# A change to a kernel

A Trainium2 kernel in raw Bass. Each change is traced through the code before it is run; then its result is given, and at the end why.

## The inputs

From the reference program:

~~~python
kernel_name = 'mk_decoder_preln_d2_seqx_r4_3b2358'
~~~

The reference program's inputs, by name, type and shape:

~~~text
x: float32 [16, 112, 512]
ctx_2048: float32 [16, 375, 512]
mask_BxSx4224_bf0: bool [16, 112, 1056]
L0_attn_weight_qkv: float32 [768, 512]
L0_attn_weight_proj: float32 [512, 512]
L0_xattn_ln_w: float32 [512]
L0_xattn_ln_b: float32 [512]
L0_xattn_wq: float32 [2048, 512]
L0_xattn_wq_scale: float32 []
L0_xattn_q_in_scale: float32 [512]
L0_xattn_wqx: float32 [2048, 512]
L0_xattn_wqx_scale: float32 []
L0_xattn_qx_in_scale: float32 [512]
L0_xattn_wk: float32 [1024, 512]
L0_xattn_wk_scale: float32 []
L0_xattn_k_in_scale: float32 [512]
L0_xattn_wv: float32 [1024, 512]
L0_xattn_wv_scale: float32 []
L0_xattn_v_in_scale: float32 [512]
L0_xattn_w_kv_x: float32 [2048, 512]
L0_xattn_qln_w: float32 [128]
L0_xattn_qln_b: float32 [128]
L0_xattn_kln_w: float32 [128]
L0_xattn_kln_b: float32 [128]
L0_xattn_qxln_w: float32 [128]
L0_xattn_qxln_b: float32 [128]
L0_xattn_kxln_w: float32 [128]
L0_xattn_kxln_b: float32 [128]
L0_xattn_wproj: float32 [512, 4096]
L0_xattn_proj_w_scale: float32 []
L0_xattn_proj_in_scale: float32 []
L0_xattn_proj_smooth: float32 [4096]
L0_ffn_gate_w: float32 [512, 8]
L0_ffn_w1: float32 [8, 512, 448]
L0_ffn_w2: float32 [8, 448, 512]
L0_ffn_w3: float32 [8, 512, 448]
L0_ffn_sw1: float32 [512, 448]
L0_ffn_sw2: float32 [448, 512]
L0_ffn_sw3: float32 [512, 448]
L0_ffn_expert_bias: float32 [8]
L1_attn_Wq: float32 [512, 512]
L1_attn_bq: float32 [512]
L1_attn_Wk: float32 [512, 512]
L1_attn_bk: float32 [512]
L1_attn_Wv: float32 [512, 512]
L1_attn_bv: float32 [512]
L1_attn_Wo: float32 [512, 512]
L1_attn_bo: float32 [512]
L1_xattn_wq: float32 [512, 512]
L1_xattn_wk: float32 [512, 512]
L1_xattn_wv: float32 [512, 512]
L1_xattn_wo: float32 [512, 512]
L1_ffn_W_up: float32 [2048, 512]
L1_ffn_W_gate: float32 [2048, 512]
L1_ffn_W_down: float32 [512, 2048]
~~~

## The kernel

This version passes the check below. Parts that the changes do not touch are left out, as marked.

~~~python
from contextlib import ExitStack
import itertools
import concourse.bass as bass
from concourse import mybir
from concourse.alu_op_type import AluOpType as ALU
F32 = mybir.dt.float32
F32R = mybir.dt.float32r
BF16 = mybir.dt.bfloat16
U16 = mybir.dt.uint16
I32 = mybir.dt.int32
ACT = mybir.ActivationFunctionType
AX = mybir.AxisListType
P = 128
B = 16
S = 112
D = 512
DC = D // P
# ... lines 18 to 20 left out
def wait(eng, sem, value):
    if isinstance(value, int) and value <= 0:
        return
    eng.wait_ge(sem, value)
# ... lines 25 to 31 left out
        mm = pe.matmul(out, a, b, start=first and n == 0, stop=last and n == len(pairs) - 1)
# ... lines 33 to 56 left out
        self.cleared = []
        self.banks = ctx.enter_context(nc.psum_tensor("bank", [P, 8, 512], F32))
        self.ps = [self.banks[:, i, :] for i in range(8)]
        self.ident = self.sb(ctx, "ident", [P, P], F32)
        self.half = self.sb(ctx, "minus_half", [P, 32], F32)
        self.eps = self.sb(ctx, "eps", [P, 32], F32)
        self.mean_var = self.sb(ctx, "mean_var", [P, B, 2], F32)
        self.rstd = self.sb(ctx, "rstd", [P, B], F32)
    def sb(self, ctx, name, shape, dt):
        return ctx.enter_context(self.nc.sbuf_tensor(name, shape, dt))
# ... lines 67 to 74 left out
        self.cleared = []
# ... lines 76 to 96 left out
def grouped_attention(k, x, following, raw, zT, mask, yrow, ahead):
    nc, ps = k.nc, k.ps
    T, GROUP = S, 4
    wq, wk, wv, wo = following.parts()
    bias_cols, bias_o = following.bias_cols, following.bias_o
    scale = 32.0 ** -0.5
# ... lines 103 to 108 left out
    with ExitStack() as ctx:
        def sb(n, shape, dt=F32):
            return k.sb(ctx, f"a1_{n}", shape, dt)
# ... lines 112 to 115 left out
        prob = sb("prob", [T, 2, 4, 4, T])
        probT = sb("probT", [T, 4, 4, T])
# ... lines 118 to 127 left out
        def tiled(bank):
            return ps[bank][:, 0:4 * T].rearrange("p (c t) -> p c t", t=T)
# ... lines 130 to 237 left out
        def _(act):
# ... lines 239 to 244 left out
            def take_unit(n):
# ... lines 246 to 248 left out
                act.activation(out[:, g % 2, m, :], ps[unit_bank(n)][:, 0:GROUP * T], ACT.Identity, scale=by,
                               bias=bias_cols[:, col:col + 1]).then_inc(s["unit_taken"], 1)
# ... lines 251 to 253 left out
            def exponential(t, r):
                act.wait_ge(s["minus_max"], 4 * t + r + 1)
                for c in range(4):
                    op = act.activation(prob[:, t % 2, r, c, :], prob[:, t % 2, r, c, :], ACT.Exp,
                                        bias=neg_max[:, r, c:c + 1], accum_out=total[:, r, c:c + 1])
                op.then_inc(s["exp_done"], 1)
# ... lines 260 to 262 left out
            def out_high(t):
                act.wait_ge(s["outT_in_psum"], t + 1)
                act.activation(oT[0][:], tiled(7), ACT.Copy).then_inc(s["out_high"], 1)
# ... lines 266 to 306 left out
        def _(dve):
            def normalise(b):
                wait(dve, s["zT_in_psum"], b - 1)
                if b >= READY:
                    dve.wait_ge(s["first_rooted"], 1 if b < 8 else 2 if b < LATE else 3)
                dve.tensor_scalar(z[:, b % 2], x[:, b, :], k.mean_var[0:T, b, 0:1], k.rstd[0:T, b:b + 1],
                                  ALU.subtract, ALU.mult).then_inc(s["z_ready"], 1)
# ... lines 314 to 334 left out
            def z_low(b):
                dve.wait_ge(s["z_high"], b + 1)
                high = zT[0][:, b // GROUP % 2, :, of_batch(b)]
                dve.tensor_tensor(zT[1][:, b // GROUP % 2, :, of_batch(b)], tiled(z_bank(b)), high.bitcast(F32),
                                  ALU.subtract).then_inc(s["z_low"], 1)
            def tops(t):
                dve.wait_ge(s["scores_in_psum"], t + 1)
                wait(dve, s["probsT_in_psum"], 4 * (t - 1))
                for r in range(4):
                    dve.tensor_tensor(prob[:, t % 2, r], tiled(r)[0:T], mask[:, None, :].to_broadcast([T, 4, T]),
                                      ALU.add).then_inc(s["scores_masked"], 1)
                    dve.wait_ge(s["scores_masked"], 4 * t + r + 1)
                    dve.tensor_reduce(neg_max[:, r], prob[:, t % 2, r], AX.X, ALU.max, negate=True)\
                        .then_inc(s["minus_max"], 1)
            def invert(t, r):
                dve.wait_ge(s["exp_done"], 4 * t + r + 2)
                wait(dve, s["probs_ready"], 4 * t)
                dve.reciprocal(inverse[:, r:r + 2], total[:, r:r + 2]).then_inc(s["inverse_ready"], 1)
            def out_low(t):
                dve.wait_ge(s["out_high"], t + 2)
                dve.tensor_tensor(oT[1][:], tiled(7), oT[0][:].bitcast(F32), ALU.subtract).then_inc(s["out_low"], 1)
            def add_out(t):
                dve.wait_ge(s["y_in_psum"], t + 2)
                dve.wait_ge(s["x_biased"], t + 1)
                dve.tensor_tensor(x[:, t, :], ps[6][0:T, :], x[:, t, :], ALU.add).then_inc(s["x_done"], 1)
# ... lines 360 to 458 left out
NT = S * B // P
QS, KS, VS, OS = (range(DC * i, DC * i + DC) for i in range(4))
# ... lines 461 to 473 left out
class HalfWeights:
# ... lines 475 to 481 left out
        self.scaled = [piece for piece in self.by_pool if self.scale_of(*piece) is not None]
# ... lines 483 to 499 left out
    def round_high(self, act, half, which):
        for i in which:
            raw, out, scale = piece_of(*self.raw, i), piece_of(*self.high, i), self.scale_of(half, i)
            act.wait_ge(self.k.weight_landed[i], 16 * (half + 1))
            if (half, i) in self.scaled:
                act.wait_ge(self.k.piece_scaled, self.scaled.index((half, i)) + 1)
                scale = None
            act.activation(out, raw, ACT.Copy, scale=1.0 if scale is None else scale).then_inc(self.k.piece_high, 1)
# ... lines 508 to 512 left out
    def low_by_dve(self, dve, half, which):
        for i in which:
            scale = self.scale_of(half, i)
# ... lines 516 to 525 left out
def normed_attention(k, name, rows, x1, inputs, io, phase, weights, arriving, products_of):
    nc, ps = k.nc, k.ps
    raw_scale, in_inverse, in_affine, smooth_inverse, proj_scale, head_ln = products_of
# ... lines 529 to 539 left out
    KT, KN = (1, S) if own else (3, KEYS // 3)
    NK = KT * KN
    H, GR = HALF_HEADS, HALF_HEADS // 2
    HS = 4 if own else 1
    NS = H // HS
    AHEAD = 2
    SLOTS = 2 if own else 3
    U = 2 + 2 * KT
    LU = 2 + KT
# ... lines 549 to 556 left out
    NV = 3 if own else 1
# ... lines 558 to 563 left out
    with ExitStack() as ctx:
        def sb(n, shape, dt=F32):
            return k.sb(ctx, f"{name}_{n}", shape, dt)
        xq = sb("xq", [P, NV, DC, P], F32R)
# ... lines 568 to 570 left out
        mv = sb("mv", [P, LU, 4, 2])
        ve = sb("ve", [P, LU, 4])
        rstd = sb("rstd", [P, LU, 4])
# ... lines 574 to 586 left out
        prob = sb("prob", [S, SLOTS, HS, NK])
        probT_rows = sb("probT", [P, 2, KT, 4 if own else 2, S])
        probT = probT_rows[0:KN]
        scaled = sb("scaled", [P, H, S])
        clipped = probT_rows[:, 0].rearrange("p j a t -> p (j a t)").bitcast(BF16).rearrange("p (h t) -> p h t", t=S) \
            if own else sb("clipped", [P, H, S], BF16)[:]
        magic = probT_rows[:, 1].rearrange("p j a t -> p (j a t)").bitcast(BF16).rearrange("p (h t) -> p h t", t=S) \
            if own else sb("magic", [P, H, S], BF16)[:]
# ... lines 595 to 782 left out
        def _(pe):
            def unit(b, n):
                bank = unit_bank(b, n)[0:unit_rows(n), :]
# ... lines 786 to 798 left out
                entry, last = next(((i, m) for i in range(b, max(b - 2, 0) - 1, -1) for m in reversed(range(U if i < b else n))
# ... lines 800 to 868 left out
            def turn_probs(b, t):
# ... lines 870 to 951 left out
        def _(act):
# ... lines 953 to 980 left out
            def take_turned(b):
                if b:
                    wait(act, s["spread_ready"], tiles(b))
                for n in range(2 * spread(b), 0 if own and spread(b) else TG):
# ... lines 985 to 990 left out
                    act.activation(out, ps[TBANK[n]][:, 0:out.shape[1]], ACT.Identity, scale=head_ln[:, at:at + 1],
                                   bias=head_ln[:, at + 1:at + 2]).then_inc(s["turned_ready"], 1)
            def exponential(b, t):
# ... lines 994 to 996 left out
                for i in range(HS):
                    h = HS * t + i
                    op = act.activation(prob[:, t % SLOTS, i, :], score_bank(t)[0:S, i * NK:(i + 1) * NK], ACT.Exp,
                                        bias=neg_max[:, h:h + 1], accum_out=total[:, h:h + 1])
# ... lines 1001 to 1072 left out
        def _(dve):
# ... lines 1074 to 1077 left out
            def measure(b, n):
                rows = unit_rows(n)
                dve.wait_ge(s["unit_in_psum"], unit_no(b, n))
                for h in range(4):
                    dve.bn_stats(stats[0:rows, n, h, :], unit_bank(b, n)[0:rows, h * P:(h + 1) * P]).then_inc(s["stat"], 1)
# ... lines 1083 to 1088 left out
            def normalise(b, n):
# ... lines 1090 to 1103 left out
            def invert(b, t):
                dve.wait_ge(s["exp_done"], NS * b + t + 1)
                dve.reciprocal(inverse[:, HS * t:HS * (t + 1)], total[:, HS * t:HS * (t + 1)]).then_inc(s["inverse"], 1)
# ... lines 1107 to 1152 left out
            def add_out(b):
                if b % GROUP == 0:
                    return
                dve.wait_ge(s["y_in_psum"], outs(b + 1))
                if own and b == 1:
                    dve.wait_ge(s["x_landed"], 16)
                tile = x[:, out_tile(b), :]
                dve.tensor_tensor(tile, ps[Y_BANK][:, :], tile, ALU.add).then_inc(s["x_done"], 1)
# ... lines 1161 to 1285 left out
SLOT = 128
SPARSE = (2 * TOKENS - EXPERTS) // SLOT + EXPERTS
SHARED = TOKENS // SLOT
LEAD = SHARED // 2 + 1
# ... lines 1290 to 1338 left out
def expert_layer(k, x, io, wt, raw, yrow, following):
    nc, ps = k.nc, k.ps
    E = EXPERTS
# ... lines 1342 to 1364 left out
    def spent(eng, n):
# ... lines 1366 to 1368 left out
        last = LEAD - 1 if j == 0 else LEAD - 1 + j
        eng.wait_ge(s[{"U": "up_in_psum", "G": "gate_in_psum", "D": "y_in_psum"}[part]], last + 1)
    with ExitStack() as ctx:
        def sb(n, shape, dt=F32):
            return k.sb(ctx, f"moe_{n}", shape, dt)
        zrow = sb("zrow", [P, ROWS, D])
        zT = sb("zT", [P, 2, 2, DC, SLOT], F32R)
# ... lines 1376 to 1383 left out
        bias = sb("bias", [S, E])
# ... lines 1385 to 1393 left out
        both = sb("both", [S, 8 + B, E])
        sums = [sb(f"sums{i}", [S, 8 + B, E]) for i in range(2)]
        before = sb("before", [S, S])
# ... lines 1397 to 1403 left out
        place = sb("place", [S, B, E])
# ... lines 1405 to 1697 left out
        def _(dve):
# ... lines 1699 to 1710 left out
            def normalise(b):
                dve.wait_ge(s["rooted"], b // 4 + 1)
                if b >= 8:
                    dve.wait_ge(s["rzT_in_psum"], b - 7)
                    dve.wait_ge(z_stored[b % 8], 16)
                dve.tensor_scalar(side[:, b % 8, :], x[:, b, :], k.mean_var[0:S, b, 0:1], k.rstd[0:S, b:b + 1],
                                  ALU.subtract, ALU.mult).then_inc(s["z_ready"], 1)
            def z_low(b):
                dve.wait_ge(s["z_high"], b + 1)
                dve.tensor_tensor(by_group(b // 4, 1)[:, :, b % 4, :],
                                  ps[b % 4][:, 0:DC * S].rearrange("p (c t) -> p c t", t=S),
                                  by_group(b // 4, 0)[:, :, b % 4, :].bitcast(F32), ALU.subtract).then_inc(s["z_low"], 1)
# ... lines 1723 to 1888 left out
def flat(t):
    return t[:].rearrange("p c n -> p (c n)")
# ... lines 1891 to 1906 left out
def wide_attention_layer(k, x, rows, io, stream, magnitudes):
    nc, ps = k.nc, k.ps
    JN, J = KEYS // 3, 3
    NK = KEYS + S
# ... lines 1911 to 1917 left out
    with ExitStack() as ctx:
        def sb(n, shape, dt=F32):
            return k.sb(ctx, f"wide_{n}", shape, dt)
        weights = [[sb(f"w{n}{i}", [P, DC, D], F32R) for i in range(2)] for n in "qkvo"]
        wq, wk, wv, wo = weights
        z = sb("z", [S, D])
        zT = [sb(f"zT{i}", [P, DC, S], F32R) for i in range(2)]
# ... lines 1925 to 1932 left out
        prob = sb("prob", [S, NK])
        probT = [sb(f"probT{i}", [JN, J + 1, S], F32R) for i in range(2)]
# ... lines 1935 to 1946 left out
        def tiled(bank):
            return ps[bank][:, 0:DC * S].rearrange("p (c t) -> p c t", t=S)
# ... lines 1949 to 2085 left out
        def _(act):
# ... lines 2087 to 2115 left out
            def out_high(b):
                act.wait_ge(s["outT_in_psum"], b + 1)
                act.activation(oT[0][:], tiled(6), ACT.Copy).then_inc(s["out_high"], 1)
# ... lines 2119 to 2161 left out
        def _(dve):
# ... lines 2163 to 2167 left out
            def normalise(b):
                wait(dve, s["zT_in_psum"], b)
                dve.tensor_scalar(z[:], x[:, b, :], k.mean_var[0:S, b, 0:1], k.rstd[0:S, bass.ts(b, 1)],
                                  ALU.subtract, ALU.mult).then_inc(s["z_ready"], 1)
            def z_low(b):
                dve.wait_ge(s["z_high"], b + 1)
                dve.tensor_tensor(zT[1][:], tiled(6), zT[0][:].bitcast(F32), ALU.subtract).then_inc(s["z_low"], 1)
            def out_low(b):
                dve.wait_ge(s["out_high"], b + 1)
                dve.tensor_tensor(oT[1][:], tiled(6), oT[0][:].bitcast(F32), ALU.subtract).then_inc(s["out_low"], 1)
# ... lines 2178 to 2199 left out
            def add_out(b):
                dve.wait_ge(s["y_in_psum"], b + 1)
                dve.tensor_tensor(x[:, b, :], ps[7][0:S, :], x[:, b, :], ALU.add).then_inc(s["x_done"], 1)
# ... lines 2203 to 2256 left out
def ternary_mlp_layer(k, x, io, stream, magnitudes):
    nc, ps = k.nc, k.ps
    GB = 4
# ... lines 2260 to 2269 left out
    with ExitStack() as ctx:
# ... lines 2271 to 2277 left out
        zT = [k.sb(ctx, f"mlp_zT{i}", [P, DC, GB * P], F32R) for i in range(2)]
# ... lines 2279 to 2291 left out
        def _(pe):
# ... lines 2293 to 2308 left out
            def step(g, one_more):
                for m in range(MC):
# ... lines 2311 to 2313 left out
                    for at, bank, sem, used in ((0, 0, "up_in_psum", "silu_ready"),
                                                (D, 2, "gate_in_psum", "h_ready")):
                        if m == 0:
                            pe.wait_ge(s["z_low"], tiles_of(g).stop)
                        if m >= 2:
                            pe.wait_ge(s[used], n - 1)
                        for c in range(DC):
                            mm = product(pe, ps[bank + m % 2][:, 0:width(g)], [signs[:, m, at + c * P:at + (c + 1) * P]],
                                         [t[:, c, 0:width(g)] for t in zT], c == 0, c == DC - 1)
# ... lines 2323 to 2334 left out
        def _(act):
            def z_high(g):
                for j in range(len(tiles_of(g))):
                    act.wait_ge(s["zT_in_psum"], GB * g + j + 1)
                    act.activation(zT[0][:, :, j * P:(j + 1) * P], ps[j].rearrange("p (c t) -> p c t", t=P),
                                   ACT.Copy).then_inc(s["z_high"], 1)
            def step(g, one_more):
                def high(m):
                    act.wait_ge(s["h_ready"], MC * g + m + 1)
                    if m >= 2:
                        act.wait_ge(s["y_in_psum"], MC * g + m - 1)
                    act.activation(hT[0][:, m % 2, 0:width(g)], h[:, m % 2, 0:width(g)], ACT.Copy).then_inc(s["h_high"], 1)
                for m in range(MC):
# ... lines 2348 to 2350 left out
                    act.activation(silu[:, m % 2, 0:width(g)], ps[m % 2][:, 0:width(g)], ACT.Silu, scale=neg_scale[:, 0:1])\
# ... lines 2352 to 2359 left out
        def _(dve):
            def normalise(g, j):
                t = GB * g + j
                wait(dve, s["zT_in_psum"], GB * (g - 1) + j + 1)
                dve.wait_ge(k.tile_rooted, t + 1)
                dve.tensor_scalar(z[:, j, :], x[:, t, :], k.mean_var[:, t, 0:1], k.rstd[:, t:t + 1],
                                  ALU.subtract, ALU.mult).then_inc(s["z_ready"], 1)
            def measure_late():
                for n, t in enumerate(LATE_TILES):
                    wait_tile(k, dve, t)
                    dve.bn_stats(stats[:, n, :], x[:, t, :]).then_inc(s["stat"], 1)
                for n, t in enumerate(LATE_TILES):
                    dve.wait_ge(s["stat"], n + 1)
                    dve.bn_aggr(k.mean_var[:, t, :], stats[:, n, :]).then_inc(s["centre"], 1)
                dve.wait_ge(s["centre"], len(LATE_TILES))
                dve.tensor_scalar(ve[:], k.mean_var[:, LATE_TILES[0]:NT, 1], EPS, None, ALU.add).then_inc(s["vareps"], 1)
            def z_low(g):
                for j in range(len(tiles_of(g))):
                    dve.wait_ge(s["z_high"], GB * g + j + 1)
                    dve.tensor_tensor(zT[1][:, :, j * P:(j + 1) * P], ps[j].rearrange("p (c t) -> p c t", t=P),
                                      zT[0][:, :, j * P:(j + 1) * P].bitcast(F32), ALU.subtract).then_inc(s["z_low"], 1)
# ... lines 2381 to 2390 left out
            def step(g, one_more):
# ... lines 2392 to 2396 left out
                for m in range(MC):
# ... lines 2398 to 2404 left out
                    if one_more and MC - 6 <= m < MC - 6 + len(tiles_of(g + 1)):
                        normalise(g + 1, m - MC + 6)
                    dve.wait_ge(s["gate_in_psum"], n + 1)
                    dve.wait_ge(s["silu_ready"], n + 1)
                    dve.scalar_tensor_tensor(out=h[:, m % 2, 0:width(g)], in0=ps[2 + m % 2][:, 0:width(g)],
                                             scalar=neg_scale[:, 1:2], in1=silu[:, m % 2, 0:width(g)], op0=ALU.mult, op1=ALU.mult).then_inc(s["h_ready"], 1)
                low(MC - 1)
                if one_more:
                    z_low(g + 1)
                dve.wait_ge(s["y_in_psum"], MC * g + MC)
                for j, t in enumerate(tiles_of(g)):
                    dve.scalar_tensor_tensor(out=x[:, t, :], in0=ps[4 + j], scalar=neg_scale[:, 2:3],
                                             in1=x[:, t, :], op0=ALU.mult, op1=ALU.add).then_inc(s["x_done"], 1)
            dve.tensor_reduce(one[:], magnitudes[:], AX.X, ALU.add).then_inc(s["sum_ready"], 1)
            for j in range(GB):
                normalise(0, j)
            dve.wait_ge(s["total_in_psum"], 1)
            dve.tensor_scalar(mean[:], ps[7][:, 0:3], 1.0 / (D * HIDDEN), 1e-8, ALU.mult, ALU.add)\
                .then_inc(s["mean_ready"], 1)
            dve.wait_ge(s["mean_ready"], 1)
            dve.tensor_scalar(neg_scale[:], mean[:], -1.0, None, ALU.mult).then_inc(s["scale_ready"], 1)
            dve.tensor_scalar(half[:, 0, :], mean[:], 0.5, None, ALU.mult).then_inc(s["scale_ready"], 1)
            dve.tensor_scalar(half[:, 1, :], mean[:], -0.5, None, ALU.mult).then_inc(s["scale_ready"], 1)
            dve.wait_ge(s["scale_ready"], 3)
            sign(0)
            z_low(0)
# ... lines 2431 to 2433 left out
        def _(pool):
            pool.wait_ge(s["vareps"], 1)
            pool.tensor_tensor(k.rstd[:, LATE_TILES[0]:NT], ve[:], k.half[:, 0:len(LATE_TILES)], ALU.pow)\
                .then_inc(k.tile_rooted, len(LATE_TILES))
        @block.sync
        def _(sp):
# ... lines 2440 to 2449 left out
            for t in range(NT):
                sp.wait_ge(s["x_done"], t + 1)
# ... lines 2452 to 2456 left out
def open_first_layer(k, io, place, xt, w, wo, mask, mask4, ident16, zeros, cols, products_of):
    nc = k.nc
    raw_scale, in_inverse, in_affine, smooth_inverse, proj_scale, head_ln = products_of
    names = ("cols_landed", "weight_high", "weight_low", "stat", "centre", "vareps", "rooted", "made", "masked",
# ... lines 2461 to 2467 left out
    with ExitStack() as ctx:
        raw = place[:].rearrange("p c n -> p (c n)")[:, 0:1024 * len(pieces)].rearrange("p (i n) -> p i n", n=1024)
# ... lines 2470 to 2473 left out
        def _(sp):
            rows = io["x_by_position"].rearrange("(t p) d -> p t d", p=P)
            for i, (a, b) in enumerate(ROW_PARTS):
                sp.dma_start(xt[:, a:b, :], rows[:, a:b, :]).then_inc(row_landed[i], 16)
# ... lines 2478 to 2481 left out
        def _(pool):
# ... lines 2483 to 2493 left out
            for i, (a, b) in enumerate(ROW_PARTS):
                pool.wait_ge(s["vareps"], i + 1)
                pool.tensor_tensor(k.rstd[:, a:b], ve[:, a:b], k.half[:, 0:b - a], ALU.pow).then_inc(s["rooted"], 1)
            pool.wait_ge(s["rooted"], len(ROW_PARTS))
# ... lines 2498 to 2504 left out
        def _(dve):
# ... lines 2506 to 2510 left out
            for i, (a, b) in enumerate(ROW_PARTS):
                dve.wait_ge(row_landed[i], 16)
                for t in range(a, b):
                    dve.bn_stats(stats[:, t, :], xt[:, t, :]).then_inc(s["stat"], 1)
                for t in range(a, b):
                    dve.wait_ge(s["stat"], t + 1)
                    dve.bn_aggr(k.mean_var[:, t, :], stats[:, t, :]).then_inc(s["centre"], 1)
                dve.wait_ge(s["centre"], b)
                dve.tensor_scalar(ve[:, a:b], k.mean_var[:, a:b, 1], EPS, None, ALU.add).then_inc(s["vareps"], 1)
# ... lines 2520 to 2525 left out
            dve.tensor_tensor(raw_scale[:], cols[:, IN_SCALE:IN_SCALE + 16].rearrange("p (v c) -> p v c", c=DC),
                              cols[:, W_SCALE:W_SCALE + 4, None].to_broadcast([P, 4, DC]), ALU.mult)\
                .then_inc(s["products"], 1)
            dve.reciprocal(smooth_inverse[:], cols[:, SMOOTH:SMOOTH + 32]).then_inc(s["products"], 1)
            dve.tensor_tensor(proj_scale[:], cols[:, PROJ_SCALE:PROJ_SCALE + 1],
                              cols[:, PROJ_SCALE + 1:PROJ_SCALE + 2], ALU.mult).then_inc(s["products"], 1)
            dve.tensor_copy(head_ln[:], cols[:, HEAD_LN:HEAD_LN + 8]).then_inc(s["products"], 1)
            dve.wait_ge(s["products"], 1)
            for part, at in zip(in_affine, (LN_W, LN_W + DC)):
                dve.tensor_tensor(part[:], in_inverse[:].rearrange("p (v c) -> p v c", c=DC),
                                  cols[:, None, at:at + DC].to_broadcast([P, 4, DC]), ALU.mult).then_inc(s["products"], 1)
            dve.wait_ge(s["products"], 7)
            for n in (0, 4):
                dve.tensor_scalar(head_ln[:, n:n + 2], head_ln[:, n:n + 2], P ** -0.5, None, ALU.mult)\
# ... lines 2540 to 2543 left out
def first_layer(k, io, weights, in_place, xt, x1, xq, wqkv, wo, mask4, ident16, in_affine, zeros):
    nc, ps = k.nc, k.ps
    T = P
# ... lines 2547 to 2559 stand in the diff
        neg_max = sb("neg_max", [T, 4, 4])
        total = sb("total", [T, 4, 4])
        inverse = sb("inverse", [T, 4, 4])
        oT = [sb(f"oT{i}", [P, DC, T], F32R) for i in range(2)]
        stats = sb("stats", [T, 6])
        mv = sb("mv", [T, NT, 2])
        ve = sb("ve", [T, NT])
        rstd = sb("rstd", [T, NT])
# ... lines 2568 to 2575 stand in the diff
            return ps[bank][:, 0:4 * T].rearrange("p (c t) -> p c t", t=T)
        def part(w, c, cols):
            return [h[:, c, cols] for h in w]
        def strip(n):
# ... lines 2580 to 2585 left out
        def _(sp):
            def store_inputs(t):
                sp.wait_ge(s["rounded"], 4 * t + 4)
                sp.dma_start(io["xq_dram"][:, :, t, :], xq_cross[:, t % 2]).then_inc(k.xq_stored[t % 2], 16)
            sp.dma_start(k.zs_dram.rearrange("(t p) d -> p t d", p=P),
                         zeros[:, None, :].to_broadcast([P, SPARSE, D])).then_inc(s["cleared"], 16)
            for which in (QS, KS, VS):
                weights.load(sp, weight_pieces(io, 0), which)
            for t in range(NT):
                sp.wait_ge(s["x_done"], t + 1)
                sp.dma_start(x1[:, 8 * t:8 * t + 8, :].rearrange("b s d -> s b d"), xt[:, t, :]).then_inc(k.x_stored, 16)
# ... lines 2597 to 2600 left out
            sp.wait_ge(s["cleared"], 16)
        @block.gpsimd
        def _(pool):
            def root(t):
                pool.wait_ge(s["vareps"], t + 1)
                pool.tensor_tensor(rstd[:, t:t + 1], ve[:, t:t + 1], k.half[:, 0:1], ALU.pow).then_inc(s["rooted"], 1)
            def lower(t):
                pool.wait_ge(s["minus_max"], t + 1)
                pool.tensor_tensor(prob[:], prob[:], neg_max[:, :, :, None].to_broadcast([T, 4, 4, NEAR]), ALU.add)\
                    .then_inc(s["lowered"], 1)
            def divide(t):
                pool.wait_ge(s["inverse_ready"], t + 1)
                pool.tensor_tensor(prob[:], prob[:], inverse[:, :, :, None].to_broadcast([T, 4, 4, NEAR]), ALU.mult)\
# ... lines 2614 to 2621 stand in the diff
                if t < NT:
                    lower(t)
                    divide(t)
                if 3 <= t:
                    add_magic(t - 3)
        @block.tensor
        def _(pe):
            def transpose_z(t):
                pe.wait_ge(s["z_ready"], t + 1)
                wait(pe, s["kv_taken"], t)
                for c in range(DC):
                    mm = pe.transpose(tiled(5)[:, c, :], z[:, c * P:(c + 1) * P], k.ident[:])
                mm.then_inc(s["zT_in_psum"], 1)
            def project_qkv(t):
                pe.wait_ge(s["z_low"], t + 1)
                wait(pe, s["k_ready"], t)
                for bank, cols, sem in ((4, slice(0, D), "q_in_psum"), (5, slice(D, D + 2 * P), "kv_in_psum")):
                    for c in range(DC):
                        mm = product(pe, ps[bank][:, 0:cols.stop - cols.start], part(zT, c, slice(0, T)),
                                     part(wqkv, c, cols), c == 0, c == DC - 1)
                    mm.then_inc(s[sem], 1)
            def transpose_q(t):
                pe.wait_ge(s["q_taken"], t + 1)
                wait(pe, s["scaled"], 4 * (t - 3))
                for c in range(DC):
                    mm = pe.transpose(tiled(6)[:, c, :], q[:, c * P:(c + 1) * P], k.ident[:])
                mm.then_inc(s["qT_in_psum"], 1)
            def transpose_k(t):
                pe.wait_ge(s["kv_taken"], t + 1)
                pe.transpose(ps[4][:, 0:T], kv[:, t % 3, 0:P], k.ident[:]).then_inc(s["kT_in_psum"], 1)
            def scores(t):
                pe.wait_ge(s["q_ready"], t + 1)
                pe.wait_ge(s["k_ready"], t + 1)
                wait(pe, s["out_low"], t - 1)
# ... lines 2656 to 2662 left out
            def project_out(t):
                pe.wait_ge(s["out_low"], t + 1)
                wait(pe, s["x_done"], t)
                for c in range(DC):
                    mm = product(pe, ps[7], part(oT, c, slice(0, T)), part(wo, c, slice(0, D)), c == 0, c == DC - 1)
                mm.then_inc(s["y_in_psum"], 1)
            def weigh_values(t):
                pe.wait_ge(s["probsT_ready"], t + 1)
                pe.wait_ge(s["scores_turned"], min(t + 2, NT))
                wait(pe, s["out_low"], t)
                for r in range(4):
                    for j in range(4):
                        mm = pe.matmul(ps[j][strip(r), 0:4 * NEAR], kv[strip(j), t % 3, P + 32 * r:P + 32 * r + 32],
                                       probT[strip(j), t % 2, r].rearrange("p c t -> p (c t)"), start=True, stop=True)
                mm.then_inc(s["outT_in_psum"], 1)
            def transpose_z2(t):
                pe.wait_ge(s["z2_ready"], t + 1)
                pe.wait_ge(s["q_ready"], min(t + 4, NT))
                wait(pe, s["scaled"], 4 * t)
                for c in range(DC):
                    mm = pe.transpose(tiled(6)[:, c, :], z2[:, c * P:(c + 1) * P], k.ident[:])
                mm.then_inc(s["z2T_in_psum"], 1)
            transpose_z(0)
            project_qkv(0)
            transpose_q(0)
            transpose_k(0)
            transpose_z(1)
            for t in range(NT + 3):
# ... lines 2691 to 2700 left out
                if t + 1 < NT:
                    transpose_q(t + 1)
                    transpose_k(t + 1)
                if t + 2 < NT:
# ... lines 2705 to 2710 stand in the diff
            def take_q(t):
                act.wait_ge(s["q_in_psum"], t + 1)
                act.activation(q[:], ps[4], ACT.Copy, scale=32.0 ** -0.5).then_inc(s["q_taken"], 1)
            def take_kv(t):
                act.wait_ge(s["kv_in_psum"], t + 1)
                wait(act, s["outT_in_psum"], t - 2)
                act.activation(kv[:, t % 3, :], ps[5][:, 0:2 * P], ACT.Copy).then_inc(s["kv_taken"], 1)
            def take_qT(t):
                act.wait_ge(s["qT_in_psum"], t + 1)
                act.activation(qT[:], tiled(6), ACT.Copy).then_inc(s["q_ready"], 1)
            def take_kT(t):
                act.wait_ge(s["kT_in_psum"], t + 1)
                act.activation(kT[:], ps[4][:, 0:T], ACT.Copy).then_inc(s["k_ready"], 1)
            def exponential(t):
                act.wait_ge(s["lowered"], t + 1)
                flat = prob[:].rearrange("p r c t -> p (r c t)")
                act.activation(flat, flat, ACT.Exp).then_inc(s["exp_done"], 1)
            def out_high(t):
                act.wait_ge(s["outT_in_psum"], t + 1)
                act.activation(in_strips(oT[0]), heads_of_strips(), ACT.Copy).then_inc(s["out_high"], 1)
            def scale_inputs(t, v):
                act.wait_ge(s["z2T_in_psum"], t + 1)
                wait(act, s["shifted"], t - 1)
                for c in range(DC):
                    op = act.activation(y[:, t % 2, v, c * T:(c + 1) * T].rearrange("p (b i) -> p b i", b=B),
# ... lines 2736 to 2774 stand in the diff
            def turn_scores(t):
                dve.wait_ge(s["scores_in_psum"], t + 1)
                wait(dve, s["probsT_ready"], t)
                dve.transpose(prob[:].rearrange("p r c t -> p r (c t)"), near_scores).then_inc(s["scores_turned"], 1)
            def tops(t):
                dve.wait_ge(s["scores_turned"], t + 1)
                dve.tensor_reduce(neg_max[:], prob[:], AX.X, ALU.max, negate=True).then_inc(s["minus_max"], 1)
            def invert(t):
                dve.wait_ge(s["exp_done"], t + 1)
                dve.tensor_reduce(total[:], prob[:], AX.X, ALU.add).then_inc(s["summed"], 1)
                dve.wait_ge(s["summed"], t + 1)
                dve.reciprocal(inverse[:], total[:]).then_inc(s["inverse_ready"], 1)
            def turn_probs(t):
                dve.wait_ge(s["divided"], t + 1)
                wait(dve, s["outT_in_psum"], t - 1)
                dve.transpose(probT[:, t % 2].rearrange("p r c t -> p (r c t)"), prob[:].rearrange("p r c t -> p (r c t)"))\
                    .then_inc(s["probsT_ready"], 1)
            def out_low(t):
                dve.wait_ge(s["out_high"], t + 1)
                dve.tensor_tensor(in_strips(oT[1]), heads_of_strips(), in_strips(oT[0]).bitcast(F32), ALU.subtract)\
                    .then_inc(s["out_low"], 1)
            def add_out(t):
                dve.wait_ge(s["y_in_psum"], t + 1)
                dve.tensor_tensor(xt[:, t, :], ps[7], xt[:, t, :], ALU.add).then_inc(s["x_done"], 1)
            def measure(t):
                dve.wait_ge(s["x_done"], t + 1)
                dve.bn_stats(stats[:], xt[:, t, :]).then_inc(s["stat"], 1)
                dve.wait_ge(s["stat"], t + 1)
                dve.bn_aggr(mv[:, t, :], stats[:]).then_inc(s["centre"], 1)
# ... lines 2804 to 2816 stand in the diff
                dve.wait_ge(s["scaled"], 4 * t + 4)
# ... lines 2818 to 2831 stand in the diff
                for v in parts:
                    if v < 3:
                        out = xq[:, v].rearrange("p b c s -> p c b s")[:, :, :, 8 * t:8 * t + 8]
                    else:
# ... lines 2836 to 2876 stand in the diff
    return raw, k.sb(ctx, f"{name}_low", shape, F32R)
def decoder(nc, io):
    with ExitStack() as top:
        k = Core(nc, top)
        constants(k)
        x1 = nc.dram_tensor("x_after_L0_attention", (B, S, D), F32, kind="Internal").ap()
        xq_dram = nc.dram_tensor("L0_quantised_inputs", (P, B, NT, DC * 8), BF16, kind="Internal").ap()
        io["xq_dram"] = xq_dram
        k.x2 = nc.dram_tensor("x_after_L0_cross_attention", (TOKENS, D), F32, kind="Internal").ap()
        k.zs_dram = nc.dram_tensor("expert_rows", (SPARSE * SLOT, D), F32, kind="Internal").ap()
# ... lines 2887 to 2892 stand in the diff
                ("raw_scale", [P, 4, DC]), ("in_inverse", [P, 16]), ("smooth_inverse", [P, 32]),
                ("proj_scale", [P, 1]), ("head_ln", [P, 8]))]
            products_of.insert(2, [k.sb(cross, n, [P, 4, DC], F32) for n in ("in_factor", "in_offset")])
            x = rows[0:S]
            w_raw, w_low = raw_and_low(k, cross, "w", [P, DC, 2048])
            with ExitStack() as place:
                a0_qkv = [k.sb(place, f"a0_qkv{i}", [P, DC, 768], F32R) for i in range(2)]
                z, q = (k.sb(place, f"a0_{n}", [P, D], F32) for n in ("z", "q"))
                zT = [k.sb(place, f"a0_zT{i}", [P, DC, P], F32R) for i in range(2)]
# ... lines 2902 to 2907 stand in the diff
            weights = HalfWeights(k, (w_raw, wo_raw), (w, wo), (w_low, wo_low), products_of[0], products_of[4])
            with ExitStack() as place:
                cross_inputs = (k.sb(place, "cross_xq_raw", [P, DC * P], BF16), k.sb(place, "cross_ctx_raw", [P, DC, KEYS], F32))
            with ExitStack() as ctx:
                xq = k.sb(ctx, "xq_self", [P, 3, B, DC, S], BF16)
                with ExitStack() as first:
                    mask4 = k.sb(first, "a0_mask4", [P, 4 * NEAR], BF16)
                    ident16 = k.sb(first, "a0_ident16", [P, P], BF16)
                    zeros = k.sb(first, "a0_zeros", [P, D], F32)
                    with ExitStack() as stage:
# ... lines 2918 to 2924 stand in the diff
            with ExitStack() as ctx:
                k.sb(ctx, "cross_xq_place", [P, DC * P], BF16)
                k.sb(ctx, "cross_ctx_place", [P, DC, KEYS], F32)
                normed_attention(k, "cross", rows, x1, xq_dram, io, "cross", weights, cross_inputs, products_of)
# ... lines 2929 to 2931 left out
        with ExitStack() as place:
            wt = k.sb(place, "moe_wt", [P, 4, 2, HC * D], F32R)
        with ExitStack() as place:
            zT = [k.sb(place, f"a1_zT{i}", [P, 2, DC, 4 * S], F32R) for i in range(2)]
        stream = k.sb(top, "stream", [P, 4 * DC * D], F32)
        with ExitStack() as seam:
# ... lines 2938 to 2943 left out
            second_attention_layer(k, x, io, stream, zT, raw, yrow, following)
# ... lines 2945 to 2950 left out
def kernel(**inputs):
# ... lines 2952 to 2998 left out
    io = {n: nc.dram_tensor(f"in_{n}", v.shape, _mybir.dt.from_np(v.dtype), kind="ExternalInput").ap()
# ... lines 3000 to 3005 left out
~~~

## The check

Each version is built for the chip and then run in the instruction-level simulator with its race detector on. The run must end, and the outputs must be finite and agree with the reference within bounds. A version can fail by a data race, a semaphore race, a deadlock, NaN or inf, wrong values, a read of memory that it has not written, or a refusal by the build. The simulator fills memory that was never written with NaN and refuses most reads of bytes that still belong to an earlier tile.

## Change 1, to the kernel above

~~~diff
--- before.py
+++ after.py
@@ -2547,13 +2547,13 @@
     names = ("z_ready", "zT_in_psum", "z_high", "z_low", "q_in_psum", "kv_in_psum", "q_taken", "kv_taken",
              "qT_in_psum", "kT_in_psum", "q_ready", "k_ready", "scores_in_psum", "minus_max", "exp_done",
              "scores_turned", "lowered", "summed", "inverse_ready", "divided", "probsT_ready", "outT_in_psum", "out_high",
-             "out_low", "y_in_psum", "x_done", "cleared", "stat", "centre", "vareps", "rooted",
+             "out_low", "y_in_psum", "x_done", "cleared", "stat", "centre", "vareps", "rooted", "z_centre", "z2_centre",
              "z2_ready", "z2T_in_psum", "scaled", "clipped", "exponent", "magic", "shifted", "rounded")
     s = {n: k.sem(f"a0_{n}") for n in names}
     with ExitStack() as ctx:
         def sb(n, shape, dt=F32):
             return k.sb(ctx, f"a0_{n}", shape, dt)
-        z, q, zT, prob, probT = in_place
+        z, q, zT, prob, probT, shifted1, magic1 = in_place
         kv = sb("kv", [T, 3, 2 * P])
         qT = sb("qT", [P, DC, T])
         kT = sb("kT", [P, T])
@@ -2568,8 +2568,10 @@
         z2 = zeros
         y = sb("y", [P, 2, 4, DC * T], BF16)
         xq_cross = sb("xq_cross", [P, 2, B, DC * 8], BF16)
-        magic = sb("magic", [P, 4, DC * T], BF16)
-        shifted = sb("shifted", [P, 4, DC * T])
+        magic = [sb("magic", [P, 4, DC * T], BF16), magic1]
+        shifted = [sb("shifted", [P, 4, DC * T]), shifted1]
+        z_centre = sb("z_centre", [T, NT])
+        z2_centre = sb("z2_centre", [T, NT])
         near_scores = k.banks[:, 0:4, 0:4 * NEAR]
         block = ctx.enter_context(nc.Block())
         def tiled(bank):
@@ -2614,8 +2616,8 @@
                     .then_inc(s["divided"], 1)
             def add_magic(t):
                 pool.wait_ge(s["magic"], t + 1)
-                wait(pool, s["rounded"], 4 * t)
-                pool.tensor_tensor(shifted[:], y[:, t % 2], magic[:], ALU.add).then_inc(s["shifted"], 1)
+                wait(pool, s["rounded"], 4 * t - 4)
+                pool.tensor_tensor(shifted[t % 2][:], y[:, t % 2], magic[t % 2][:], ALU.add).then_inc(s["shifted"], 1)
             for t in range(NT + 2):
                 if t >= 2:
                     root(t - 2)
@@ -2705,6 +2707,18 @@
                     transpose_z(t + 2)
         @block.scalar
         def _(act):
+            def normalise(t):
+                act.wait_ge(s["z_centre"], 1)
+                wait(act, s["zT_in_psum"], t)
+                act.activation(z[:], xt[:, t, :], ACT.Identity, scale=k.rstd[:, t:t + 1], bias=z_centre[:, t:t + 1])\
+                    .then_inc(s["z_ready"], 1)
+            def normalise_twice(t):
+                act.wait_ge(s["z2_centre"], t + 1)
+                if t == 0:
+                    act.wait_ge(s["cleared"], 16)
+                wait(act, s["z2T_in_psum"], t)
+                act.activation(z2[:], xt[:, t, :], ACT.Identity, scale=rstd[:, t:t + 1], bias=z2_centre[:, t:t + 1])\
+                    .then_inc(s["z2_ready"], 1)
             def z_high(t):
                 act.wait_ge(s["zT_in_psum"], t + 1)
                 act.activation(zT[0][:], tiled(5), ACT.Copy).then_inc(s["z_high"], 1)
@@ -2736,39 +2750,56 @@
                                         tiled(6)[:, c, :].rearrange("p (i b) -> p b i", b=B), ACT.Identity,
                                         scale=in_affine[0][:, v, c:c + 1], bias=in_affine[1][:, v, c:c + 1])
                 op.then_inc(s["scaled"], 1)
+            normalise(0)
             z_high(0)
+            normalise(1)
             take_q(0)
             take_kv(0)
             take_qT(0)
             take_kT(0)
             z_high(1)
-            for t in range(NT + 3):
+            for t in range(NT - 1):
                 if t >= 3:
                     scale_inputs(t - 3, 1)
                     scale_inputs(t - 3, 2)
-                if 1 <= t < NT + 1:
+                if t >= 1:
                     out_high(t - 1)
                 if t >= 3:
                     scale_inputs(t - 3, 3)
-                if t < NT:
-                    exponential(t)
-                if t + 1 < NT:
-                    take_q(t + 1)
-                    take_kv(t + 1)
-                    take_qT(t + 1)
-                    take_kT(t + 1)
+                exponential(t)
+                if t + 2 < NT:
+                    normalise(t + 2)
+                take_q(t + 1)
+                take_kv(t + 1)
+                take_qT(t + 1)
+                take_kT(t + 1)
+                if t >= 2:
+                    normalise_twice(t - 2)
                 if t + 2 < NT:
                     z_high(t + 2)
-                if t >= NT:
-                    weights.round_high(act, 0, (QS, KS, VS)[t - NT])
-                if 2 <= t < NT + 2:
+                if t >= 2:
                     scale_inputs(t - 2, 0)
+            out_high(NT - 2)
+            scale_inputs(NT - 4, 1)
+            scale_inputs(NT - 4, 2)
+            exponential(NT - 1)
+            scale_inputs(NT - 4, 3)
+            normalise_twice(NT - 3)
+            scale_inputs(NT - 3, 0)
+            scale_inputs(NT - 3, 1)
+            out_high(NT - 1)
+            weights.round_high(act, 0, QS[0:2])
+            normalise_twice(NT - 2)
+            scale_inputs(NT - 2, 0)
+            scale_inputs(NT - 2, 1)
+            weights.round_high(act, 0, QS[2:4])
+            normalise_twice(NT - 1)
+            scale_inputs(NT - 1, 0)
+            scale_inputs(NT - 1, 1)
+            weights.round_high(act, 0, KS)
+            weights.round_high(act, 0, VS)
         @block.vector
         def _(dve):
-            def normalise(t):
-                wait(dve, s["zT_in_psum"], t)
-                dve.tensor_scalar(z[:], xt[:, t, :], k.mean_var[:, t, 0:1], k.rstd[:, t:t + 1],
-                                  ALU.subtract, ALU.mult).then_inc(s["z_ready"], 1)
             def z_low(t):
                 dve.wait_ge(s["z_high"], t + 1)
                 dve.tensor_tensor(zT[1][:], tiled(5), zT[0][:].bitcast(F32), ALU.subtract).then_inc(s["z_low"], 1)
@@ -2804,13 +2835,17 @@
                 dve.wait_ge(s["centre"], t + 1)
                 dve.tensor_scalar(ve[:, t:t + 1], mv[:, t, 1:2], 1.0 + EPS, EPS * EPS, ALU.mult, ALU.add)\
                     .then_inc(s["vareps"], 1)
-            def normalise_twice(t):
+            def centre_twice(t):
                 dve.wait_ge(s["rooted"], t + 1)
-                if t == 0:
-                    dve.wait_ge(s["cleared"], 16)
-                wait(dve, s["z2T_in_psum"], t)
-                dve.tensor_scalar(z2[:], xt[:, t, :], mv[:, t, 0:1], rstd[:, t:t + 1], ALU.subtract, ALU.mult)\
-                    .then_inc(s["z2_ready"], 1)
+                dve.scalar_tensor_tensor(out=z2_centre[:, t:t + 1], in0=mv[:, t, 0:1], scalar=-1.0,
+                                         in1=rstd[:, t:t + 1], op0=ALU.mult, op1=ALU.mult).then_inc(s["z2_centre"], 1)
+            def scale_inputs(t, v):
+                dve.wait_ge(s["z2T_in_psum"], t + 1)
+                for c in range(DC):
+                    op = dve.tensor_scalar(y[:, t % 2, v, c * T:(c + 1) * T].rearrange("p (b i) -> p b i", b=B),
+                                           tiled(6)[:, c, :].rearrange("p (i b) -> p b i", b=B),
+                                           in_affine[0][:, v, c:c + 1], in_affine[1][:, v, c:c + 1], ALU.mult, ALU.add)
+                op.then_inc(s["scaled"], 1)
             def flat(a):
                 return a.rearrange("p v n -> p (v n)")
             def shift(t):
@@ -2818,14 +2853,16 @@
                 yt = flat(y[:, t % 2])
                 dve.tensor_scalar(yt, yt, FP8_MAX, -FP8_MAX, ALU.min, ALU.max).then_inc(s["clipped"], 1)
                 dve.wait_ge(s["clipped"], t + 1)
-                dve.tensor_scalar(flat(magic[:]).bitcast(U16), yt.bitcast(U16), 0x7F80, 0x7F80,
+                mt = flat(magic[t % 2][:])
+                dve.tensor_scalar(mt.bitcast(U16), yt.bitcast(U16), 0x7F80, 0x7F80,
                                   ALU.bitwise_and, ALU.bitwise_and).then_inc(s["exponent"], 1)
                 dve.wait_ge(s["exponent"], t + 1)
-                dve.tensor_scalar(flat(magic[:]), flat(magic[:]), 2.0 ** -6, 1.5 * 2.0 ** 20, ALU.max, ALU.mult)\
+                dve.tensor_scalar(mt, mt, 2.0 ** -6, 1.5 * 2.0 ** 20, ALU.max, ALU.mult)\
                     .then_inc(s["magic"], 1)
             def add_last_magic():
+                last = (NT - 1) % 2
                 dve.wait_ge(s["magic"], NT)
-                dve.tensor_tensor(flat(shifted[:]), flat(y[:, (NT - 1) % 2]), flat(magic[:]), ALU.add)\
+                dve.tensor_tensor(flat(shifted[last][:]), flat(y[:, last]), flat(magic[last][:]), ALU.add)\
                     .then_inc(s["shifted"], 1)
             def round_back(t, parts):
                 dve.wait_ge(s["shifted"], t + 1)
@@ -2836,41 +2873,60 @@
                         wait(dve, k.xq_stored[t % 2], 16 * (t // 2))
                         out = xq_cross[:, t % 2].rearrange("p b (c s) -> p c b s", s=8)
                     dve.tensor_tensor(out,
-                                      shifted[:, v].rearrange("p (c b s) -> p c b s", b=B, s=8),
-                                      magic[:, v].rearrange("p (c b s) -> p c b s", b=B, s=8),
+                                      shifted[t % 2][:, v].rearrange("p (c b s) -> p c b s", b=B, s=8),
+                                      magic[t % 2][:, v].rearrange("p (c b s) -> p c b s", b=B, s=8),
                                       ALU.subtract).then_inc(s["rounded"], 1)
-            normalise(0)
+            dve.scalar_tensor_tensor(out=z_centre[:], in0=k.mean_var[:, 0:NT, 0], scalar=-1.0, in1=k.rstd[:, 0:NT],
+                                     op0=ALU.mult, op1=ALU.mult).then_inc(s["z_centre"], 1)
             z_low(0)
-            normalise(1)
             turn_scores(0)
-            for t in range(NT + 4):
-                if t + 1 < NT:
-                    z_low(t + 1)
-                if 2 <= t < NT + 2:
+            for t in range(NT - 1):
+                z_low(t + 1)
+                if t >= 2:
                     measure(t - 2)
-                if t + 2 < NT:
-                    normalise(t + 2)
-                if t < NT:
-                    tops(t)
+                tops(t)
                 if t >= 4:
-                    round_back(t - 4, range(4) if t - 4 < NT - 1 else (2, 3))
-                if 1 <= t < NT + 1:
+                    round_back(t - 4, range(4))
+                if t >= 1:
                     out_low(t - 1)
-                if t < NT:
-                    invert(t)
-                if 2 <= t < NT + 2:
-                    normalise_twice(t - 2)
-                if 3 <= t < NT + 3:
+                invert(t)
+                if t >= 2:
+                    centre_twice(t - 2)
+                if t >= 3:
                     shift(t - 3)
-                if t - 3 == NT - 1:
-                    add_last_magic()
-                    round_back(NT - 1, (0, 1))
-                if 1 <= t < NT + 1:
+                if t >= 1:
                     add_out(t - 1)
-                if t < NT:
-                    turn_probs(t)
-                if t + 1 < NT:
-                    turn_scores(t + 1)
+                turn_probs(t)
+                turn_scores(t + 1)
+            tops(NT - 1)
+            measure(NT - 3)
+            out_low(NT - 2)
+            round_back(NT - 5, range(4))
+            centre_twice(NT - 3)
+            invert(NT - 1)
+            shift(NT - 4)
+            turn_probs(NT - 1)
+            add_out(NT - 2)
+            scale_inputs(NT - 3, 2)
+            scale_inputs(NT - 3, 3)
+            measure(NT - 2)
+            out_low(NT - 1)
+            round_back(NT - 4, range(4))
+            centre_twice(NT - 2)
+            shift(NT - 3)
+            add_out(NT - 1)
+            measure(NT - 1)
+            scale_inputs(NT - 2, 2)
+            scale_inputs(NT - 2, 3)
+            round_back(NT - 3, range(4))
+            centre_twice(NT - 1)
+            shift(NT - 2)
+            scale_inputs(NT - 1, 2)
+            scale_inputs(NT - 1, 3)
+            round_back(NT - 2, range(4))
+            shift(NT - 1)
+            add_last_magic()
+            round_back(NT - 1, range(4))
 def raw_and_low(k, ctx, name, shape):
     with ExitStack() as place:
         raw = k.sb(place, f"{name}_raw", shape, F32)
@@ -2887,6 +2943,9 @@
         with ExitStack() as place:
             k.sb(place, "x_tiles", [P, NT, D], F32)
             k.full_tile = k.sb(place, "full_tile", [P, HALF_HEADS, P], F32R)
+        with ExitStack() as place:
+            k.sb(place, "first_x_tiles", [P, NT, D], F32)
+            magic1 = k.sb(place, "a0_magic1", [P, 4, DC * P], BF16)
         rows = k.sb(top, "x", [P, B, D], F32)
         with ExitStack() as cross:
             products_of = [k.sb(cross, n, shape, F32) for n, shape in (
@@ -2902,6 +2961,7 @@
                 a0_o = [k.sb(place, f"a0_o{i}", [P, DC, D], F32R) for i in range(2)]
                 prob = k.sb(place, "a0_prob", [P, 4, 4, NEAR], F32)
                 probT = k.sb(place, "a0_probT", [P, 2, 4, 4, NEAR], F32)
+                shifted1 = k.sb(place, "a0_shifted1", [P, 4, DC * P], F32)
             w = k.sb(cross, "w", [P, DC, 2048], F32R)
             wo = k.sb(cross, "wo", [P, HALF_HEADS, D], F32R)
             wo_raw, wo_low = raw_and_low(k, cross, "wo", [P, HALF_HEADS, D])
@@ -2918,7 +2978,7 @@
                         mask = k.sb(stage, "a0_mask", [P, P], F32)
                         cols = k.sb(stage, "cols", [P, COLUMNS], F32)
                         open_first_layer(k, io, w_raw, rows[:, 0:NT, :], a0_qkv, a0_o, mask, mask4, ident16, zeros, cols, products_of)
-                    first_layer(k, io, weights, (z, q, zT, prob, probT), rows[:, 0:NT, :], x1, xq, a0_qkv, a0_o,
+                    first_layer(k, io, weights, (z, q, zT, prob, probT, shifted1, magic1), rows[:, 0:NT, :], x1, xq, a0_qkv, a0_o,
                                 mask4, ident16, products_of[2], zeros)
                 k.next_stage()
                 normed_attention(k, "self", rows, x1, xq, io, "self", weights, cross_inputs, products_of)
~~~

### Trace

1. The hunks in order.
- Names: adds semaphores `z_centre` and `z2_centre`. `in_place` gains `shifted1, magic1`.
- Buffers: `magic` and `shifted` become pairs indexed by `t % 2`. New `z_centre` and `z2_centre` are `[T, NT]`.
- Pool `add_magic`: waits `rounded` at `4 * t - 4`.
- ACT: gains `normalise` (xt to z) and `normalise_twice` (xt to z2). Its loop stops at NT-2 and the tail is written out.
- DVE: loses both normalises; gains `centre_twice`, a `scale_inputs` reading bank 6, and a written-out tail.
- `decoder`: `magic1` is placed after a `first_x_tiles` placeholder; `shifted1` goes after `a0_probT`.

2. Sizes. NT = 16·112/128 = 14. `rows` is 16·2048 = 32768 B per partition, and `xt` is `rows[:, 0:NT, :]`, 28672 B. `magic1` is 4·512·2 = 4096 B, placed after a 28672 B placeholder, so it fills exactly `rows[:, 14:16]`. No printed first-layer line touches those two rows. `k.full_tile` has the same start; its printed use is only the placement, and its writers are left out.
`shifted1` is 8192 B at the end of the `place` stack. Before it stand a0_qkv 24576, z and q 4096, zT 4096, a0_o 16384, then prob and probT. It therefore begins above 49152, past `w` (32768 B), so `round_high` of QS, KS and VS into `w` does not reach it. The weights loaded by the printed `sp` loop are only `(QS, KS, VS)`; the wo region it shares is not among them. The remaining lines of that queue are left out.

3. Are the new operands legal and written first? `z_centre` is written whole by one `scalar_tensor_tensor` over `[T, NT]`, from statistics finished in the previous block. ACT waits `z_centre` ≥ 1. `centre_twice(t)` waits `rooted` t+1; its `mv` input is behind `centre` in `measure(t)`. ACT takes `rstd` and `z2_centre` as `[P,1]` fp32 operands after `z2_centre` t+1, so Pool's write is ordered through DVE. The formula is x·rstd − mean·rstd, the same value as before. The DVE form has two fp32 pointer scalars of one dtype and a single PSUM input, which the Trainium skill allows. Legal.

4. First trips. ACT `normalise(0)` increments `z_ready`; PE `transpose_z(0)`; `z_high(0)`; `normalise(1)` waits `zT_in_psum` 1, so z is free. PE `transpose_z(1)` waits `kv_taken` 1, from `take_kv(0)` before `z_high(1)`. No cycle.
`z2` is `zeros`: its DMA reader is covered by `act.wait_ge(s["cleared"], 16)`, moved along with the write.

5. Middle trip t = 6. ACT `exponential(6)`, `normalise(8)` waits `zT_in_psum` 8 (transpose_z(7), PE trip 5). Then takes of 7, then `normalise_twice(4)` waits `z2_centre` 5, given by `centre_twice(4)` after `invert(6)`, which needs only `exponential(6)`. `transpose_z2(4)` needs `q_ready` 8, from `take_qT(7)`, already ahead on ACT. `scale_inputs(4, 0)` follows. `add_out(t)` overwrites `xt` only after `y_in_psum`, which descends from `z_ready`, so the ACT read is finished.

6. Double buffers. `add_magic(t)` writes `shifted[t % 2]`, last read by `round_back(t-2)`, whose end is 4(t−2)+4 = 4t−4: the constant matches. `shift(t)` writes `magic[t % 2]` behind its own wait for `clipped` t+1, which covers the read in `round_back(t-2)`, earlier on DVE; that one waited `shifted` t−1, which covers Pool's read. In the tail: shift(10) after round_back(9), shift(11) after round_back(10), shift(12) after round_back(11), shift(13) after round_back(12). `add_last_magic` writes shifted[1], last read by round_back(11).

7. `y` slots. DVE `scale_inputs` has no `shifted` wait. Does it overwrite y still read by Pool? (11,2) reuses the slot of t = 9; `round_back(9)` earlier waited `shifted` 10. (12,2) follows round_back(10), and (13,2) follows round_back(11). All closed. ACT keeps `wait(act, s["shifted"], t - 1)`.

8. `scaled` now has two incrementers. Can a wait be met by the wrong ones? Through t = 10 all 44 are ACT's. For t = 11, ACT gives two and DVE two. `shift(11)` and `transpose_z2(12)` wait 48. ACT's (12,0) needs `z2T_in_psum` 13, produced only after 48. Hence 48, 52 and 56 each need every increment. No ambiguity. `shifted` 14 by DVE comes after round_back(12) has waited 13.

9. Tail for deadlock. DVE: tops(13), measure(11), out_low(12), round_back(9), centre_twice(11), invert(13), shift(10), turn_probs(13), add_out(12), scale(11,2..3). ACT: out_high(12), scale(10,1), (10,2), exponential(13), scale(10,3), normalise_twice(11), scale(11,0..1), out_high(13).
PE's order lines are left out. Old ACT put `scale_inputs(11, 0)` before `out_high(13)`, so PE in the working version had z2(11) before project_out(13); the PE order is untouched.
Pool: add_magic(10) needs magic 11 and rounded 36, which round_back(8) has met. root(12) follows, after measure(12). centre_twice(12) and shift(11) come next; add_magic(11) needs rounded 40, met by round_back(9). add_magic(12) needs shift(12) and rounded 44.
`round_high(QS[0:2])` before scale(12,0), and QS[2:4] before scale(13,0), come no earlier against those scales than in the old loop. KS comes later, and VS is again last on ACT. The tail runs out.

10. `round_high` writes into `w`, overlapping a0_qkv, z, q and zT. After `out_high(13)`, `take_qT(13)` and `take_kT(13)` are past, so every PE read of those is done.

11. Bank 6. Scale(11,0..1) on ACT and scale(11,2..3) on DVE both wait only `z2T_in_psum` 12 and may read `tiled(6)` at once. The two write disjoint `v` parts of y, and PE's next write waits 48. There is no conflicting write. On silicon, though, the Trainium skill's PSUM page says simultaneous ScalarE and VectorE reads of one bank × quadrant collide. Whether the simulator's detector counts two reads is not shown; as a data dependence nothing is unordered.

12. `round_back(13, range(4))` gives 4 increments, total 56, the same as before; `store_inputs(13)` waits 56.

13. Weighing. Dependences, counts and buffers close. The riskiest access is the concurrent read of bank 6 by ACT and DVE, a hardware hazard; the line that orders everything else on that bank is `wait(pe, s["scaled"], 4 * t)`. A data race in the memory sense needs a write, and none overlaps. The forecast is a pass, with a bank conflict the main remaining risk.

Verdict before the run: it passes the check (chance of passing: 69 in 100).

### Result

The version failed with a data race.

~~~text
PsumBankConflict: PSUM bank conflict (core 0): Activation READ(bank) and the earlier DVE READ(bank) both use PSUM bank 6, partitions 0-31, and nothing orders them: the earlier instruction is DVE instruction #290 and engine Activation is only synchronized with DVE instructions through #275.
Prior Instruction I-2937 : DVE TensorScalarPtr out=[dt.bfloat16@a0_y_set+3968:[[4096, 128], [1, 128]]] in=[dt.float32@bank_set+3456:[[4096, 128], [1, 16], [16, 8]], dt.float32@in_factor_set+15:[[16, 128], [1, 1]], dt.float32@in_offset_set+15:[[16, 128], [1, 1]]] op0=AluOpType.mult reverse0=False op1=AluOpType.add reverse1=False apply_transpose=False is_tensor_scalar_addr=False is_scalar_tensor_tensor=False is_tensor_tensor_scan=False negate_second_output=False  update:S[a0_scaled]++1
Current Instruction I-2394 : ACT Activation wait:S[a0_shifted]>=10 out=[dt.bfloat16@a0_y_set+2048:[[4096, 128], [1, 128]]] in=[dt.float32@bank_set+3072:[[4096, 128], [1, 16], [16, 8]], dt.float32@in_offset_set:[[16, 128], [1, 1]], dt.float32@in_factor_set:[[16, 128], [1, 1]], 0] func=ActivationFunctionType.Identity 
~~~

## Trying a fix

Step 11 found it: ACT's `wait:S[a0_shifted]>=10` and y offset 2048 are (11, 0); DVE's 3968 is (11, 3), c = 3, both reading bank 6. The added DVE `scale_inputs` needs ACT's two `scaled` increments first, also for t = 12 and 13.

~~~diff
--- before.py
+++ after.py
@@ -2842,4 +2842,5 @@
             def scale_inputs(t, v):
                 dve.wait_ge(s["z2T_in_psum"], t + 1)
+                dve.wait_ge(s["scaled"], 4 * t + v)
                 for c in range(DC):
                     op = dve.tensor_scalar(y[:, t % 2, v, c * T:(c + 1) * T].rearrange("p (b i) -> p b i", b=B),
~~~

DVE's v = 2 waits 46, 50 and 54, each met only after ACT's v = 0 and 1; v = 3 also waits for DVE's own v = 2. ACT's next bank 6 read follows PE's wait for 48 or 52. ACT's two scales need `centre_twice(t)` and `shift(t - 2)`, both already ahead on DVE, so no cycle appears. A second fault later in the tail, or in left-out users of `magic1`'s place, is the remaining risk. Chance of passing: 86 in 100.

The patched version passed the check.

The pass confirms that ordering DVE's reads of bank 6 after ACT's removes the conflict; it was not run on a chip. The patch cures the fault. It gives up the overlap of the two engines' scaling in tiles 11, 12 and 13, but keeps the split of the work. At v = 3 the wait for 4t + 3 also waits for DVE's own v = 2, which this fault did not require. The one function covers all three tiles.

## Why change 1 failed

The deciding rule is that a read against a read on one bank and quadrant is a conflict when the readers are ScalarE and VectorE and nothing orders them. The Trainium skill's PSUM page states it, and the check enforces it. Before the change ACT alone scaled the `z2` transposes, so no second engine read bank 6 beside it. On a chip, reads that overlap raise error 1004 and mostly return wrong data, by that page (not run).

The trace in hindsight. Steps 11 and 13 went wrong. Step 11 found the exact pair and cited the collision rule. Its "both wait only `z2T_in_psum` 12" is wrong for ACT, whose scales also wait `shifted` 10, but `round_back(9)` on DVE has waited for that count before DVE scales tile 11, so it does not order the reads. Step 11 then left open whether the simulator counts two reads and closed on "as a data dependence nothing is unordered". Step 13 set the pair aside with "A data race in the memory sense needs a write" and forecast a pass. The rule already cited counts reads against reads, which was reason enough to look for an order between the readers and to forecast a failure.

Step 13 also leans on `wait(pe, s["scaled"], 4 * t)`, which orders PE's next write to the bank but not the two readers. Nor does that line order everything else there, as step 13 says: `transpose_q` has its own wait, `wait(pe, s["scaled"], 4 * (t - 3))`, and `transpose_z2` waits for `q_ready`, which orders its write after the read in `take_qT`.

The recounts in steps 6, 7 and 8 hold: 4t−4, the `y` slots, and 48, 52 and 56. The patched version passed, so no second fault showed.

To carry over. When part of one engine's work on a PSUM tile moves to another engine, treat two unordered reads of the same bank and quadrant by ScalarE and VectorE as a conflict, even with no write among them. Look for waits that order one reader after the other, directly or through other engines, not only for their common producer's.
